# A change to a kernel

A Trainium2 kernel in raw Bass. Each change is traced through the code before it is run; then its result is given, and at the end why.

## The inputs

The reference program's inputs, by name, type and shape:

~~~text
x: float32 [6250, 256]
src: int32 [200000]
dst: int32 [200000]
edge_attr_64: float32 [200000, 64]
edge_weight: float32 [200000]
L0_gnn_weight: float32 [256, 256]
L0_gnn_attn_l: float32 [4, 64]
L0_gnn_attn_r: float32 [4, 64]
L1_gnn_ln_g: float32 [256]
L1_gnn_ln_b: float32 [256]
L1_gnn_Wq: float32 [256, 256]
L1_gnn_bq: float32 [256]
L1_gnn_Wk: float32 [256, 256]
L1_gnn_bk: float32 [256]
L1_gnn_Wv: float32 [256, 256]
L1_gnn_bv: float32 [256]
L1_gnn_Wo: float32 [256, 256]
L1_gnn_bo: float32 [256]
L1_gnn_Wdk: float32 [256, 64]
L1_gnn_bdk: float32 [256]
L1_gnn_Wdv: float32 [256, 64]
L1_gnn_bdv: float32 [256]
~~~

## The kernel

This version passes the check below. Parts that the changes do not touch are left out, as marked.

~~~python
import math
from contextlib import ExitStack
import concourse.bass as bass
from concourse import mybir
P = 128
F32 = mybir.dt.float32
F32R = mybir.dt.float32r
BF16 = mybir.dt.bfloat16
I32 = mybir.dt.int32
U32 = mybir.dt.uint32
ALU = mybir.AluOpType
ACT = mybir.ActivationFunctionType
AX = mybir.AxisListType
EPS = 1e-5
SLOPE = 0.01
CUTOFF = 5.0
H = 256
HEADS = 4
DH = H // HEADS
# ... lines 20 to 28 left out
             "tiles": (LOT, LOT), "tiles_before": (0, LOT)}
    def __init__(self, eng, name, kinds):
        self.eng, self.kinds = eng, kinds.split()
        self.now, self.next, self.after, self.now16, self.next16, self.tiles, self.tiles_before = (
            eng.alloc_register(f"{name}_{x}") if x in self.kinds else None
            for x in ("now", "next", "after", "now16", "next16", "tiles", "tiles_before"))
# ... lines 35 to 40 left out
                 "tiles": self.tiles, "tiles_before": self.tiles_before}
        return [(every[kind], kind) for kind in self.kinds]
    def tile(self, j):
        return self.eng.snap(self.tiles, min_val=LOT) + (j + 1)
# ... lines 45 to 55 left out
def gnn_kernel(nc, x, src_tiles, dst_tiles, edge_weight_tiles, src_first, dst_first, attr_groups, n_edges,
               weight, attn_l, attn_r, ln_g, ln_b, wqkv_t, bqkv, wo_t, bo, wd_t, bd, out):
    N = x.shape[0]
    BLOCKS = src_tiles.shape[1] // BLOCK_TILES
    TILES = -(-N // (P * LOT)) * LOT
    NP = TILES * P
    assert NP >= N + P, "a window that starts at the last node stays in the tables"
    LOTS = TILES // LOT
    FULL, REST = N // P, N % P
    TAB = H + 2 * HEADS
    MASKED = BLOCKS * BLOCK - n_edges
    xt_tab = nc.dram_tensor("xt_tab", (NP, TAB), F32, kind="Internal").ap()
    q_tab = nc.dram_tensor("q_tab", (NP, 2 * H), F32, kind="Internal").ap()
    kv_tab = nc.dram_tensor("kv_tab", (NP, 2 * H), F32, kind="Internal").ap()
    sum_tab = nc.dram_tensor("sum_tab", (NP, H), F32, kind="Internal").ap()
    with ExitStack() as top:
        def keep(name, shape, dt):
            return top.enter_context(nc.sbuf_tensor(name, shape, dt))
        x_sb = keep("x_sb", [P, TILES, H], F32)
# ... lines 75 to 79 left out
        bias_qkv = keep("bias_qkv", [P, 3 * H], F32)
# ... lines 81 to 84 left out
        first_idx = keep("first_idx", [P, 2, TILES], I32)
        window_f = keep("window_f", [P, BLOCKS], F32)
        walk = keep("walk", [P, 2, BLOCKS], I32)
        total = keep("total", [P, 1], I32)
        wd_hi_lo = keep("wd_hi_lo", [P, 2 * H], F32R)
        wd_bias = keep("wd_bias", [P, 2 * H], F32R)
        with nc.cleanup_on_exit(), ExitStack() as ctx:
            def sb(name, shape, dt):
                return ctx.enter_context(nc.sbuf_tensor(name, shape, dt))
            def psum(name, shape, dt):
                return ctx.enter_context(nc.psum_tensor(name, shape, dt))
            def sem(name):
                return nc.alloc_semaphore(name=name)
# ... lines 98 to 136 left out
            turned, turned_copied, projected, projected_copied, out_free = (
                sem(n) for n in ("turned", "turned_copied", "projected", "projected_copied", "out_free"))
            with nc.Block() as block:
                @block.sync
                def _(sp):
# ... lines 142 to 161 left out
                def _(pool):
# ... lines 163 to 189 left out
                    for j in range(LOT):
                        first = ((LOTS - 1) * LOT + j) * P
                        if first < N:
                            rows = min(P, N - first)
                            load(slice(first, first + rows), j, rows)
                @block.scalar
                def _(act):
# ... lines 197 to 209 left out
                    act.dma_start(bd_raw[64:65, :], bd.unsqueeze(0)).then_inc(wd_landed, 16)
                    act.dma_start(bd_raw[96:97, :], bd.unsqueeze(0)).then_inc(wd_landed, 16)
                    act.dma_start(x_sb[:, 0:FULL, :], x[0:FULL * P, :].rearrange("(i p) c -> p i c", p=P)).then_inc(x_landed, 16)
                    act.wait_ge(pad_zero, 1)
                    act.dma_start(x_sb[0:REST, FULL, :], x[FULL * P:N, :]).then_inc(x_landed, 16)
                    turn = Turns(act, "act_project", "tiles tiles_before")
                    act.sem_inc(turned_copied, LOT)
                    nc.scalar.preload_act_table(ACT.Sin)
                    with act.Fori(0, LOTS):
                        for j in range(LOT):
                            act.wait_ge(turned, turn.tile(j))
                            wait_slot(act, projected, j, turn)
                            nc.scalar.copy(x_t[:, j % 2, :], turned_ps[:, j % 2, 0:H]).then_inc(turned_copied, 1)
                        turn.step()
                    act.wait_ge(wd_landed, 64)
                    nc.scalar.copy(wd_hi_lo[:], wd_raw[:]).then_inc(wd_rounded, 1)
                    nc.scalar.copy(wd_bias[0:R, :], wd_raw[0:R, :]).then_inc(wd_rounded, 1)
                    nc.scalar.copy(wd_bias[R:P, :], bd_raw[R:P, :]).then_inc(wd_rounded, 1)
                    act.wait_ge(angle_ready, 1)
                    nc.scalar.activation(phase[:], wrapped[:], ACT.Sin, bias=half_pi[:], scale=-math.pi / CUTOFF).then_inc(sine_ready, 1)
# ... lines 230 to 232 left out
                def _(pe):
                    pe.wait_ge(ident_ready, 2)
                    turn = Turns(pe, "pe_project", "now16 tiles tiles_before")
                    pe.sem_inc(turned, LOT)
                    pe.sem_inc(projected, LOT)
                    def turn_tile(j, lands):
                        if lands:
                            pe.wait_ge(landed[j], turn.now16)
                        wait_slot(pe, turned_copied, j, turn)
                        for k in range(2):
                            last = nc.tensor.transpose(turned_ps[:, j % 2, k * P:(k + 1) * P], x_in[:, j, k * P:(k + 1) * P], ident[:])
                        last.then_inc(turned, 1)
                    def lot_products(lands):
                        turn_tile(0, lands[0])
                        for j in range(LOT):
                            if j + 1 < LOT:
                                turn_tile(j + 1, lands[j + 1])
                            pe.wait_ge(turned_copied, turn.tile(j))
# ... lines 251 to 266 left out
                def _(dve):
# ... lines 268 to 285 left out
                    nc.vector.tensor_copy(b_wide[:], ln_cols[:, 1, :].unsqueeze(2).broadcast_to([P, 2, P])).then_inc(b_ready, 1)
# ... lines 287 to 289 left out
                    nc.vector.tensor_reduce(ends[:, 1, :], by_block, AX.X, ALU.max).then_inc(ends_ready, 1)
                    then(nc.vector.tensor_reduce(ends[:, 0, :], by_block, AX.X, ALU.min))
                    nc.vector.tensor_scalar(ends[:, 0, :], ends[:, 0, :], -1.0, None, ALU.mult).then_inc(ends_ready, 1)
# ... lines 293 to 305 left out
                    nc.vector.scalar_tensor_tensor(out=wrapped[:], in0=wrapped[:], scalar=-1.0, in1=wrapped[:], op0=ALU.mult, op1=ALU.max).then_inc(angle_ready, 1)
# ... lines 307 to 309 left out
                    for k in range(2):
                        nc.vector.tensor_scalar(wqkv[:, k, :], wqkv[:, k, :], ln_cols[:, 0, k:k + 1], None, ALU.mult)
                    dve.wait_ge(all_ready, 1)
                    nc.vector.tensor_scalar(window_f[:], all_ends[:, 0, :], -1.0, None, ALU.mult)
                    then(nc.vector.tensor_tensor(spread[:], all_ends[:, 1, :], all_ends[:, 0, :], ALU.add))
# ... lines 315 to 317 left out
                    nc.vector.tensor_scalar(walk[:, 0, :], spread_i[:], 1, None, ALU.add)
                    then(nc.vector.tensor_copy(spread[:], spread_i[:]))
                    then(nc.vector.tensor_reduce(further[:], spread[:], AX.X, ALU.add))
                    nc.vector.tensor_scalar(total[:], further[:], float(BLOCKS), None, ALU.add)
                    dve.wait_ge(iota_ready, 2)
                    nc.vector.tensor_copy(steps[:], steps_i[:])
                    nc.vector.tensor_copy(iota[:], iota_i[:].unsqueeze(2).broadcast_to([P, P, GROUP]))
                    turn = Turns(dve, "dve_project", "tiles tiles_before")
# ... lines 326 to 333 left out
                    nc.vector.tensor_tensor(wd_hi_lo[R:P, :], wd_raw[R:P, :], wd_hi_lo[R:P, :], ALU.subtract)
                    nc.vector.tensor_tensor(wd_bias[96:97, :], bd_raw[96:97, :], wd_bias[96:97, :], ALU.subtract)
                    dve.wait_ge(sine_ready, 1)
                    then(nc.vector.tensor_scalar(phase[:], phase[:], -0.5, 0.5, ALU.mult, ALU.add))
                    nc.vector.tensor_tensor(cut[:], cut[:], phase[:], ALU.mult)
        layer0(nc, dict(
            x_sb=x_sb, ident=ident, wqkv=wqkv, bias_qkv=bias_qkv, first_idx=first_idx,
            xt_tab=xt_tab, q_tab=q_tab, kv_tab=kv_tab, sum_tab=sum_tab, TILES=TILES, TAB=TAB))
        edge_stage(nc, dict(
            ident_bf=ident_bf, iota=iota, steps=steps, src_tiles=src_tiles, dst_f=dst_f, cut=cut, window_f=window_f, walk=walk, total=total,
            wd_hi_lo=wd_hi_lo, wd_bias=wd_bias, q_tab=q_tab, kv_tab=kv_tab, sum_tab=sum_tab, attr_groups=attr_groups,
            NP=NP, N=N, BLOCKS=BLOCKS))
        output_stage(nc, dict(
            x_sb=x_sb, ident=ident, wo=wo, bo_rep=bo_rep, sum_tab=sum_tab, out=out, TILES=TILES, LOTS=LOTS, N=N))
def wait_slot(eng, group, j, turn):
    if j >= 2:
        eng.wait_ge(group, turn.tile(j - 2))
    else:
        eng.wait_ge(group, turn.tile_before(LOT - 2 + j))
class Scope:
    def __init__(self, nc, ctx, prefix):
        self.nc, self.ctx, self.prefix = nc, ctx, prefix
    def sb(self, name, shape, dt):
        return self.ctx.enter_context(self.nc.sbuf_tensor(self.prefix + name, shape, dt))
    def psum(self, name, shape, dt):
        return self.ctx.enter_context(self.nc.psum_tensor(self.prefix + name, shape, dt))
    def sem(self, name):
        return self.nc.alloc_semaphore(name=self.prefix + name)
    def sems(self, name, n):
        return [self.sem(f"{name}{j}") for j in range(n)]
def layer0(nc, shared):
# ... lines 365 to 372 stand in the diff
    with nc.cleanup_on_exit(), ExitStack() as ctx:
        scope = Scope(nc, ctx, "l0_")
        sb, psum, sem, sems = scope.sb, scope.psum, scope.sem, scope.sems
        by_src = sb("by_src", [P, RING, TAB], F32)
        by_dst = sb("by_dst", [P, RING, TAB], F32)
        score = sb("score", [P, 2, C, HEADS], F32)
        leaky = sb("leaky", [P, 2, C, HEADS], F32)
        top_score = sb("top_score", [P, 2, C], F32)
        prob = sb("prob", [P, 2, C, HEADS], F32)
        total = sb("total", [P, 2, C], F32)
# ... lines 383 to 436 stand in the diff
                for k in range(TILES // LOT):
# ... lines 438 to 450 stand in the diff
                def turn_tile(t):
                    pe.wait_ge(normed_ready, t + 1)
                    if t >= 2:
                        pe.wait_ge(turned_copied, t - 1)
                    for k in range(2):
                        last = nc.tensor.transpose(turned_ps[:, t % 2, k * P:(k + 1) * P], normed[:, t % RING, k * P:(k + 1) * P], ident[:])
                    last.then_inc(turned, 1)
                turn_tile(0)
                turn_tile(1)
                pe.wait_ge(rows_ready, 1)
                for t in range(TILES):
                    if t + 2 < TILES:
# ... lines 463 to 477 stand in the diff
                    last.then_inc(kv_done, 1)
            @block.scalar
            def _(act):
                def copy_turned(t):
                    act.wait_ge(turned, t + 1)
                    if t >= SLOTS:
# ... lines 484 to 646 stand in the diff
                dve.wait_ge(rows_zero, 1)
# ... lines 648 to 678 stand in the diff
        self.eng, self.kinds = eng, kinds.split()
        self.cur, self.prev, self.prev2, self.now16, self.next16, self.now32, self.late32 = (
            eng.alloc_register(f"{name}_{x}") if x in self.kinds else None
            for x in ("cur", "prev", "prev2", "now16", "next16", "now32", "late32"))
        for register, kind in self.registers():
            eng.reg_mov(register, self.KINDS[kind][0])
    def registers(self):
        every = {"cur": self.cur, "prev": self.prev, "prev2": self.prev2, "now16": self.now16, "next16": self.next16,
                 "now32": self.now32, "late32": self.late32}
        return [(every[kind], kind) for kind in self.kinds]
    def of(self, c, lag):
        return self.cur if c >= lag else self.prev
    def of_last(self, c, lag):
        assert c >= lag
        return self.prev
    def before(self, c, lag):
        return self.prev if c >= lag else self.prev2
# ... lines 696 to 698 left out
def edge_stage(nc, shared):
    ident_bf, iota, steps, src_tiles, dst_f, cut, window_f, walk, total, wd_hi_lo, wd_bias = (
        shared[n] for n in ("ident_bf", "iota", "steps", "src_tiles", "dst_f", "cut", "window_f", "walk", "total", "wd_hi_lo", "wd_bias"))
    q_tab, kv_tab, sum_tab, attr_groups, NP, N, BLOCKS = (
        shared[n] for n in ("q_tab", "kv_tab", "sum_tab", "attr_groups", "NP", "N", "BLOCKS"))
    G = GROUP
    GROUPS = BLOCK_TILES // G
    HALF = BLOCK_TILES // 2
    with nc.cleanup_on_exit(), ExitStack() as ctx:
        scope = Scope(nc, ctx, "e_")
        sb, psum, sem, sems = scope.sb, scope.psum, scope.sem, scope.sems
# ... lines 710 to 727 left out
        q_ps = psum("q_ps", [P, G, H], F32)
        hot_ps = psum("hot_ps", [P, 2 * G, P], BF16)
        sum_ps = psum("sum_ps", [P, 2 * H], F32)
        attr_landed, idx_landed, q_landed = sems("attr_landed", GROUPS), sems("idx_landed", 2), sem("q_landed")
        kv_landed = [sems(f"kv_landed{i}_", 2) for i in range(GROUPS)]
        stored, prior_landed, all_stored = sem("stored"), sem("prior_landed"), sem("all_stored")
        high_ready, low_ready, hot_ready, turned, hot_t_ready = (
            sems(n, GROUPS) for n in ("high_ready", "low_ready", "hot_ready", "turned", "hot_t_ready"))
        gate_done, silu_ready, q_done, gated_ready, dotted, weighed_ready = (
            [sems(f"{n}{i}_", 2) for i in range(GROUPS)]
            for n in ("gate_done", "silu_ready", "q_done", "gated_ready", "dotted", "weighed_ready"))
        silu_dot_ready, attn_ready, summed = (sems(n, GROUPS) for n in ("silu_dot_ready", "attn_ready", "summed"))
        place_ready, cut_ready, sums_ready = sem("place_ready"), sem("cut_ready"), sem("sums_ready")
        go, ones_step, pool_ready, dve_ready = sem("go"), sem("ones_step"), sem("pool_ready"), sem("dve_ready")
# ... lines 742 to 755 left out
        with nc.Block() as block:
            @block.sync
            def _(sp):
# ... lines 759 to 768 left out
                def load_idx(half, t):
                    sp.wait_ge(go, 1)
                    sp.wait_ge(gated_ready[2 * half + 1][1], visit.prev)
                    sp.dma_start(idx[:, half * HALF:(half + 1) * HALF],
                                 src_tiles[:, bass.ds(t * BLOCK_TILES + half * HALF, HALF)]).then_inc(idx_landed[half], 16)
                def rows_of(register):
                    row = nc.s_assert_within(sp.snap(register), 0, NP - P,
# ... lines 776 to 787 left out
                with sp.Fori(0, BLOCKS) as t:
                    n = visits(sp, t)
                    node = sp.value_load(walk[0:1, 1, bass.ds(t, 1)], min_val=0, max_val=N - 1)
                    with sp.Fori(0, n) as r:
# ... lines 792 to 797 left out
                        sp.wait_ge(q_done[GROUPS - 1][1], visit.prev)
                        sp.dma_start(q_win[:].bitcast(F32), q_tab[bass.ds(window_row(sp, node, r), P), :]).then_inc(q_landed, 16)
# ... lines 800 to 811 left out
            def _(pool):
                visit = Visits(pool, "pool_e", "now16")
                pool.sem_inc(go, 1)
                def gather(k):
                    pool.indirect_dma_start(kv[:, k, :], None, kv_tab,
                                            bass.IndirectOffsetOnAxis(ap=idx[:, k:k + 1], axis=0)).then_inc(kv_landed[k // G][k % G // 2], 16)
# ... lines 818 to 836 left out
            def _(pe):
# ... lines 838 to 901 left out
            def _(act):
# ... lines 903 to 921 left out
                def weigh(c):
                    s = slot(c, 3)
                    act.wait_ge(attn_ready[s], visit.of(c, 3))
                    if c == 0:
                        act.wait_ge(summed[GROUPS - 1], visit.prev2)
                    else:
                        act.wait_ge(summed[c - 1], visit.prev)
                    for k in range(G):
                        last = nc.scalar.activation(weighed_hot[:, s % 2, k, :], hot[:, s, :, k], ACT.Copy, scale=attn[:, s * G + k:s * G + k + 1])
                        if k % 2:
                            last.then_inc(weighed_ready[s][k // 2], 1)
# ... lines 933 to 954 left out
            def _(dve):
# ... lines 956 to 978 left out
                def dot_rows(c, p):
# ... lines 980 to 983 left out
                    for k in (2 * p, 2 * p + 1):
                        rows = gated[:, s * G + k, 0:H]
# ... lines 986 to 1045 left out
def output_stage(nc, shared):
    x_sb, ident, wo, bo_rep, sum_tab, out, TILES, LOTS, N = (
        shared[n] for n in ("x_sb", "ident", "wo", "bo_rep", "sum_tab", "out", "TILES", "LOTS", "N"))
    with nc.cleanup_on_exit(), ExitStack() as ctx:
        scope = Scope(nc, ctx, "o_")
        sb, psum, sem, sems = scope.sb, scope.psum, scope.sem, scope.sems
        sums = sb("sums", [P, LOT, H], F32)
        sums_t = sb("sums_t", [P, 2, 2 * P], F32)
        summed = sb("summed", [P, LOT, H], F32)
        stats = sb("stats", [P, LOT, 6], F32)
        mean_var = sb("mean_var", [P, LOT, 2], F32)
        padded_var = sb("padded_var", [P, LOT], F32)
        inverse = sb("inverse", [P, LOT], F32)
        rstd = sb("rstd", [P, LOT], F32)
        shift = sb("shift", [P, LOT], F32)
# ... lines 1061 to 1064 left out
        turned, turned_copied, done, biased, sum_ready, stat_ready, result_ready, result_free = (
            sem(n) for n in ("turned", "turned_copied", "done", "biased", "sum_ready", "stat_ready", "result_ready", "result_free"))
        var_ready, padded, inverse_ready, rstd_ready, shift_ready = (
            sem(n) for n in ("var_ready", "padded", "inverse_ready", "rstd_ready", "shift_ready"))
        with nc.Block() as block:
            @block.sync
            def _(sp):
# ... lines 1072 to 1080 left out
            def _(pool):
# ... lines 1082 to 1100 left out
                for j in range(LOT):
                    first = ((LOTS - 1) * LOT + j) * P
                    if first < N:
                        rows = min(P, N - first)
# ... lines 1105 to 1109 left out
            def _(pe):
# ... lines 1111 to 1132 left out
            def _(act):
# ... lines 1134 to 1142 left out
                def root():
                    act.wait_ge(inverse_ready, turn.next)
                    nc.scalar.activation(rstd[:], inverse[:], ACT.Sqrt).then_inc(rstd_ready, 1)
                def norm(j):
                    act.wait_ge(shift_ready, turn.now)
                    act.wait_ge(result_free, turn.tile_before(j))
                    nc.scalar.activation(result[:, j, :], summed[:, j, :], ACT.Identity, bias=shift[:, j:j + 1],
                                         scale=rstd[:, j:j + 1]).then_inc(result_ready, 1)
# ... lines 1151 to 1208 left out
    tiles = -(-n_nodes // (P * LOT)) * LOT
# ... lines 1210 to 1212 left out
        last = values[n_edges - BLOCK:].reshape(1, BLOCK_TILES, P)
# ... lines 1214 to 1217 left out
        last = values[n_edges - BLOCK:].reshape(-1, SPAN, R)
# ... lines 1219 to 1243 left out
~~~

## The check

Each version is built for the chip and then run in the instruction-level simulator with its race detector on. The run must end, and the outputs must be finite and agree with the reference within bounds. A version can fail by a data race, a semaphore race, a deadlock, NaN or inf, wrong values, a read of memory that it has not written, or a refusal by the build. The simulator fills memory that was never written with NaN and refuses most reads of bytes that still belong to an earlier tile. The race detector takes semaphore waits and drains, with what follows from them, as order. Queue order serves between TensorE's matmuls and transposes, except in the row-tile case below; on another engine it does not order a compute instruction's write after an earlier compute instruction's read, whatever the distance. It also counts as data races, when nothing orders them, two engines on one PSUM bank and 32-partition quadrant, reads included; two matmuls from different row tiles of one tiling mode into one bank and quadrant; and two Pool instructions in which different Q7 cores both read or both write the same 16 partitions, the cores being counted from each operand's start partition. A wait on an engine's compute instruction covers its earlier compute instructions. Most reads of SBUF or PSUM bytes last written under another tensor's name are refused, padding included.

## Change 1, to the kernel above

~~~diff
--- before.py
+++ after.py
@@ -365,8 +365,14 @@
     x_sb, ident, wqkv, bias_qkv, first_idx = (shared[n] for n in ("x_sb", "ident", "wqkv", "bias_qkv", "first_idx"))
     xt_tab, q_tab, kv_tab, sum_tab, TILES, TAB = (shared[n] for n in ("xt_tab", "q_tab", "kv_tab", "sum_tab", "TILES", "TAB"))
     C = 5
-    CHUNKS = TILES // C
+    SIZES = (2, 3) + (C,) * (TILES // C - 1)
+    CHUNKS = len(SIZES)
+    STARTS = [sum(SIZES[:g]) for g in range(CHUNKS)]
+    assert sum(SIZES) == TILES
+    CHUNK_OF = [g for g in range(CHUNKS) for _ in range(SIZES[g])]
+    LANDED = [16 * sum(SIZES[g % 3:g + 1:3]) for g in range(CHUNKS)]
     RING = 2 * C
+    OUT = 6
     SLOTS = 3
     LOW_ROW = 32
     BIAS_ROWS = 64
@@ -383,54 +389,70 @@
         inverted_total = sb("inverted_total", [P, 2, C], F32)
         alpha = sb("alpha", [P, 2, C, HEADS], F32)
         weighed = sb("weighed", [P, 3, H], F32)
+        halved = sb("halved", [P, 3, 2 * DH], F32)
         mixed = sb("mixed", [P, 3, DH], F32)
         summed = sb("summed", [P, RING, H], F32)
-        stats = sb("stats", [P, 2, RING, 6], F32)
-        mean_var = sb("mean_var", [P, 2, 2, C, 2], F32)
-        padded_var = sb("padded_var", [P, 2, 2, C], F32)
-        inverse = sb("inverse", [P, 2, 2, C], F32)
-        rstd = sb("rstd", [P, 2, 2, C], F32)
-        shift = sb("shift", [P, 2, 2, C], F32)
+        stats = sb("stats", [P, RING, 6], F32)
+        mean_var = sb("mean_var", [P, CHUNKS, C, 2], F32)
+        padded_var = sb("padded_var", [P, CHUNKS, C], F32)
+        unit_var = sb("unit_var", [P, CHUNKS, C], F32)
+        padded_unit = sb("padded_unit", [P, CHUNKS, C], F32)
+        unit_inverse = sb("unit_inverse", [P, CHUNKS, C], F32)
+        inverse = sb("inverse", [P, CHUNKS, 2, C], F32)
+        rstd = sb("rstd", [P, CHUNKS, 2, C], F32)
+        shift = sb("shift", [P, CHUNKS, 2, C], F32)
         normed = sb("normed", [P, RING, H], F32)
         normed_t = sb("normed_t", [P, SLOTS, 2 * P], F32)
-        q_out = sb("q_out", [P, RING, 2 * H], F32R)
-        kv_out = sb("kv_out", [P, RING, 2 * H], F32)
-        bias_rows = sb("bias_rows", [BIAS_ROWS, 3 * H], F32R)
+        q_full = sb("q_full", [P, OUT, H], F32)
+        q_out = sb("q_out", [P, OUT, 2 * H], F32R)
+        kv_out = sb("kv_out", [P, OUT, 2 * H], F32)
+        bias_rows = sb("bias_rows", [BIAS_ROWS, 2 * H], F32R)
         ones_rows = sb("ones_rows", [BIAS_ROWS, P], F32R)
         zeros = sb("zeros", [P, H], F32)
         turned_ps = psum("turned_ps", [P, 2, 512], F32)
         q_ps = psum("q_ps", [P, SLOTS, 512], F32)
         kv_ps = psum("kv_ps", [P, SLOTS, 2 * H], F32)
-        src_landed, dst_landed = sems("src_landed", 2), sems("dst_landed", 2)
+        src_landed, dst_landed = sems("src_landed", 3), sems("dst_landed", 3)
         scored, leaked, topped, centred, exped, totalled, inverted, alpha_ready = (
             sem(n) for n in ("scored", "leaked", "topped", "centred", "exped", "totalled", "inverted", "alpha_ready"))
-        weighed_ready, mixed_ready, sum_ready, x1_ready, normed_ready = (
-            sem(n) for n in ("weighed", "mixed", "sum", "x1", "normed_ready"))
-        stat_ready, var_ready, padded, inverse_ready, rstd_ready, shift_ready = (
-            sems(n, 2) for n in ("stat", "var_ready", "padded", "inverse_ready", "rstd_ready", "shift_ready"))
-        turned, turned_copied, q_done, kv_done, q_high, q_low, kv_copied = (
-            sem(n) for n in ("turned", "turned_copied", "q_done", "kv_done", "q_high", "q_low", "kv_copied"))
-        q_stored, kv_stored = sems("q_stored", RING), sems("kv_stored", RING)
+        weighed_ready, halved_ready, mixed_ready, sum_ready, x1_ready, normed_ready = (
+            sem(n) for n in ("weighed", "halved", "mixed", "sum", "x1", "normed_ready"))
+        stat_ready, var_ready, padded, first_inverse, unit_ready, unit_padded, unit_inverted, inverse_ready, rstd_ready, shift_ready = (
+            sem(n) for n in ("stat", "var_ready", "padded", "first_inverse", "unit_ready", "unit_padded", "unit_inverted", "inverse_ready",
+                             "rstd_ready", "shift_ready"))
+        turned, turned_copied, q_done, q_biased, kv_done, q_high, q_low, kv_copied = (
+            sem(n) for n in ("turned", "turned_copied", "q_done", "q_biased", "kv_done", "q_high", "q_low", "kv_copied"))
+        q_stored, kv_stored = sems("q_stored", OUT), sems("kv_stored", OUT)
         zero_ready, sums_zeroed, rows_zero, rows_high, rows_ready = (
             sem(n) for n in ("zero_ready", "sums_zeroed", "rows_zero", "rows_high", "rows_ready"))
         def chunk(g):
-            return range(g * C, (g + 1) * C)
+            return range(STARTS[g], STARTS[g] + SIZES[g]) if 0 <= g < CHUNKS else range(0)
         def rows(t):
             return slice(t * P, (t + 1) * P)
         with nc.Block() as block:
             @block.gpsimd
             def _(pool):
+                def first_norm(g):
+                    pool.wait_ge(shift_ready, g + 1)
+                    for i, t in enumerate(chunk(g)):
+                        nc.gpsimd.tensor_scalar(x_sb[:, t, :], summed[:, t % RING, :], rstd[:, g, 0, i:i + 1], shift[:, g, 0, i:i + 1],
+                                                ALU.mult, ALU.add).then_inc(x1_ready, 1)
                 for g in range(CHUNKS):
-                    if g >= 2:
-                        pool.wait_ge(scored, g - 1)
+                    last = chunk(g)[-1]
+                    if last >= RING:
+                        pool.wait_ge(scored, CHUNK_OF[last - RING] + 1)
                     for t in chunk(g):
                         pool.indirect_dma_start(by_src[:, t % RING, :], None, xt_tab,
-                                                bass.IndirectOffsetOnAxis(ap=first_idx[:, 0, t:t + 1], axis=0)).then_inc(src_landed[g % 2], 16)
+                                                bass.IndirectOffsetOnAxis(ap=first_idx[:, 0, t:t + 1], axis=0)).then_inc(src_landed[g % 3], 16)
                     for t in chunk(g):
                         if t >= RING:
                             pool.wait_ge(weighed_ready, t - RING + 1)
                         pool.indirect_dma_start(by_dst[:, t % RING, :], None, xt_tab,
-                                                bass.IndirectOffsetOnAxis(ap=first_idx[:, 1, t:t + 1], axis=0)).then_inc(dst_landed[g % 2], 16)
+                                                bass.IndirectOffsetOnAxis(ap=first_idx[:, 1, t:t + 1], axis=0)).then_inc(dst_landed[g % 3], 16)
+                    if g >= 2:
+                        first_norm(g - 2)
+                first_norm(CHUNKS - 2)
+                first_norm(CHUNKS - 1)
             @block.sync
             def _(sp):
                 sp.wait_ge(zero_ready, 1)
@@ -438,13 +460,13 @@
                     sp.dma_start(sum_tab[k * LOT * P:(k + 1) * LOT * P, :].rearrange("(i p) c -> p i c", p=P),
                                  zeros[:].unsqueeze(1).broadcast_to([P, LOT, H])).then_inc(sums_zeroed, 16)
                 for t in range(TILES):
+                    sp.wait_ge(kv_copied, t + 1)
+                    sp.dma_start(kv_tab[rows(t), :], kv_out[:, t % OUT, :]).then_inc(kv_stored[t % OUT], 16)
                     sp.wait_ge(q_low, t + 1)
-                    sp.dma_start(q_tab[rows(t), :], q_out[:, t % RING, :].bitcast(F32)).then_inc(q_stored[t % RING], 16)
-                    sp.wait_ge(kv_copied, t + 1)
-                    sp.dma_start(kv_tab[rows(t), :], kv_out[:, t % RING, :]).then_inc(kv_stored[t % RING], 16)
-                for s in range(RING):
-                    sp.wait_ge(q_stored[s], 16 * (TILES // RING))
-                    sp.wait_ge(kv_stored[s], 16 * (TILES // RING))
+                    sp.dma_start(q_tab[rows(t), :], q_out[:, t % OUT, :].bitcast(F32)).then_inc(q_stored[t % OUT], 16)
+                for s in range(OUT):
+                    sp.wait_ge(q_stored[s], 16 * len(range(s, TILES, OUT)))
+                    sp.wait_ge(kv_stored[s], 16 * len(range(s, TILES, OUT)))
                 sp.wait_ge(sums_zeroed, 16 * (TILES // LOT))
             @block.tensor
             def _(pe):
@@ -463,15 +485,14 @@
                         turn_tile(t + 2)
                     pe.wait_ge(turned_copied, t + 1)
                     if t >= SLOTS:
-                        pe.wait_ge(q_low, t - SLOTS + 1)
-                    nc.tensor.matmul(q_ps[:, t % SLOTS, 0:H], ones_rows[:], bias_rows[:, 0:H], start=True, stop=False)
+                        pe.wait_ge(q_biased, t - SLOTS + 1)
                     for k in range(2):
                         last = nc.tensor.matmul(q_ps[:, t % SLOTS, 0:H], normed_t[:, t % SLOTS, k * P:(k + 1) * P], wqkv[:, k, 0:H],
-                                                start=False, stop=(k == 1))
+                                                start=(k == 0), stop=(k == 1))
                     last.then_inc(q_done, 1)
                     if t >= SLOTS:
                         pe.wait_ge(kv_copied, t - SLOTS + 1)
-                    nc.tensor.matmul(kv_ps[:, t % SLOTS, :], ones_rows[:], bias_rows[:, H:3 * H], start=True, stop=False)
+                    nc.tensor.matmul(kv_ps[:, t % SLOTS, :], ones_rows[:], bias_rows[:], start=True, stop=False)
                     for k in range(2):
                         last = nc.tensor.matmul(kv_ps[:, t % SLOTS, :], normed_t[:, t % SLOTS, k * P:(k + 1) * P], wqkv[:, k, H:3 * H],
                                                 start=False, stop=(k == 1))
@@ -484,163 +505,163 @@
                         act.wait_ge(kv_done, t - SLOTS + 1)
                     nc.scalar.copy(normed_t[:, t % SLOTS, :], turned_ps[:, t % 2, 0:H]).then_inc(turned_copied, 1)
                 def round_q(t):
-                    act.wait_ge(q_done, t + 1)
-                    if t >= RING:
-                        act.wait_ge(q_stored[t % RING], 16 * (t // RING))
-                    nc.scalar.copy(q_out[:, t % RING, 0:H], q_ps[:, t % SLOTS, 0:H]).then_inc(q_high, 1)
+                    act.wait_ge(q_biased, t + 1)
+                    if t >= OUT:
+                        act.wait_ge(q_stored[t % OUT], 16 * (t // OUT))
+                    nc.scalar.copy(q_out[:, t % OUT, 0:H], q_full[:, t % OUT, :]).then_inc(q_high, 1)
                 def copy_kv(t):
                     act.wait_ge(kv_done, t + 1)
-                    if t >= RING:
-                        act.wait_ge(kv_stored[t % RING], 16 * (t // RING))
-                    nc.scalar.copy(kv_out[:, t % RING, :], kv_ps[:, t % SLOTS, :]).then_inc(kv_copied, 1)
+                    if t >= OUT:
+                        act.wait_ge(kv_stored[t % OUT], 16 * (t // OUT))
+                    nc.scalar.copy(kv_out[:, t % OUT, :], kv_ps[:, t % SLOTS, :]).then_inc(kv_copied, 1)
                 def evacuate(t):
                     if 0 <= t < TILES:
                         copy_turned(t)
                     if 0 <= t - 2 < TILES:
-                        round_q(t - 2)
                         copy_kv(t - 2)
+                    if 0 <= t - 3 < TILES:
+                        round_q(t - 3)
                 def probabilities(g):
                     act.wait_ge(centred, g + 1)
                     if g >= 2:
                         act.wait_ge(alpha_ready, g - 1)
-                    nc.scalar.activation(prob[:, g % 2, :, :], score[:, g % 2, :, :], ACT.Exp).then_inc(exped, 1)
-                def root(norm, g):
-                    act.wait_ge(inverse_ready[norm], g + 1)
-                    nc.scalar.activation(rstd[:, norm, g % 2, :], inverse[:, norm, g % 2, :], ACT.Sqrt).then_inc(rstd_ready[norm], 1)
-                def first_norm(g, i):
-                    t = g * C + i
+                    nc.scalar.activation(prob[:, g % 2, 0:SIZES[g], :], score[:, g % 2, 0:SIZES[g], :], ACT.Exp).then_inc(exped, 1)
+                def root(g):
+                    act.wait_ge(inverse_ready, g + 1)
+                    nc.scalar.activation(rstd[:, g, :, 0:SIZES[g]], inverse[:, g, :, 0:SIZES[g]], ACT.Sqrt).then_inc(rstd_ready, 1)
+                def second_norm(g, i):
+                    t = STARTS[g] + i
                     if i == 0:
-                        act.wait_ge(shift_ready[0], g + 1)
-                    nc.scalar.activation(x_sb[:, t, :], summed[:, t % RING, :], ACT.Identity,
-                                         bias=shift[:, 0, g % 2, i:i + 1], scale=rstd[:, 0, g % 2, i:i + 1]).then_inc(x1_ready, 1)
-                def second_norm(g, i):
-                    t = g * C + i
-                    if i == 0:
-                        act.wait_ge(shift_ready[1], g + 1)
+                        act.wait_ge(shift_ready, g + 1)
                     if t >= RING:
                         act.wait_ge(turned, t - RING + 1)
-                    nc.scalar.activation(normed[:, t % RING, :], x_sb[:, t, :], ACT.Identity,
-                                         bias=shift[:, 1, g % 2, i:i + 1], scale=rstd[:, 1, g % 2, i:i + 1]).then_inc(normed_ready, 1)
+                    nc.scalar.activation(normed[:, t % RING, :], summed[:, t % RING, :], ACT.Identity,
+                                         bias=shift[:, g, 1, i:i + 1], scale=rstd[:, g, 1, i:i + 1]).then_inc(normed_ready, 1)
                 act.wait_ge(rows_zero, 1)
                 for row in (0, LOW_ROW):
-                    last = nc.scalar.copy(bias_rows[row:row + 1, :], bias_qkv[row:row + 1, :])
+                    last = nc.scalar.copy(bias_rows[row:row + 1, :], bias_qkv[row:row + 1, H:3 * H])
                 last.then_inc(rows_high, 1)
-                for g in range(CHUNKS + 2):
-                    first = (g - 2) * C
+                for g in range(CHUNKS + 1):
+                    leaving = list(chunk(g - 1))
+                    for t in leaving[0:1]:
+                        evacuate(t)
                     if g < CHUNKS:
                         probabilities(g)
-                    evacuate(first)
-                    if 0 <= g - 1 < CHUNKS:
-                        root(1, g - 1)
-                        for i in range(C):
-                            second_norm(g - 1, i)
-                            if i == 2:
-                                evacuate(first + 1)
+                    for t in leaving[1:3]:
+                        evacuate(t)
+                    if g < CHUNKS:
+                        root(g)
+                        for i in range(SIZES[g]):
+                            second_norm(g, i)
+                            if i % 2:
+                                for t in leaving[3 + i // 2:4 + i // 2]:
+                                    evacuate(t)
                     else:
-                        evacuate(first + 1)
-                    evacuate(first + 2)
-                    evacuate(first + 3)
-                    if g < CHUNKS:
-                        root(0, g)
-                        for i in range(C):
-                            first_norm(g, i)
-                            if i == 2:
-                                evacuate(first + 4)
-                    else:
-                        evacuate(first + 4)
-                evacuate(TILES)
-                evacuate(TILES + 1)
+                        for t in leaving[3:]:
+                            evacuate(t)
+                for t in range(TILES, TILES + 3):
+                    evacuate(t)
             @block.vector
             def _(dve):
+                def add_bias(t):
+                    if 0 <= t < TILES:
+                        dve.wait_ge(q_done, t + 1)
+                        if t >= OUT:
+                            dve.wait_ge(q_low, t - OUT + 1)
+                        nc.vector.tensor_tensor(q_full[:, t % OUT, :], q_ps[:, t % SLOTS, 0:H], bias_qkv[:, 0:H], ALU.add).then_inc(q_biased, 1)
                 def low_q(t):
                     if 0 <= t < TILES:
                         dve.wait_ge(q_high, t + 1)
-                        nc.vector.tensor_tensor(q_out[:, t % RING, H:2 * H], q_ps[:, t % SLOTS, 0:H], q_out[:, t % RING, 0:H], ALU.subtract).then_inc(q_low, 1)
+                        nc.vector.tensor_tensor(q_out[:, t % OUT, H:2 * H], q_full[:, t % OUT, :], q_out[:, t % OUT, 0:H], ALU.subtract).then_inc(q_low, 1)
+                def queries(tiles):
+                    for t in tiles:
+                        add_bias(t - 2)
+                        low_q(t - 4)
                 def scores(g):
-                    s = g % 2
-                    dve.wait_ge(src_landed[s], 16 * C * (g // 2 + 1))
-                    dve.wait_ge(dst_landed[s], 16 * C * (g // 2 + 1))
-                    ring = slice(s * C, (s + 1) * C)
+                    s, n = g % 2, SIZES[g]
+                    dve.wait_ge(src_landed[g % 3], LANDED[g])
+                    dve.wait_ge(dst_landed[g % 3], LANDED[g])
+                    first = STARTS[g] % RING
+                    ring = slice(first, first + n)
                     if g >= 2:
                         dve.wait_ge(exped, g - 1)
-                    nc.vector.tensor_tensor(score[:, s, :, :], by_src[:, ring, H:H + HEADS], by_dst[:, ring, H + HEADS:], ALU.add).then_inc(scored, 1)
+                    nc.vector.tensor_tensor(score[:, s, 0:n, :], by_src[:, ring, H:H + HEADS], by_dst[:, ring, H + HEADS:], ALU.add).then_inc(scored, 1)
                     dve.wait_ge(scored, g + 1)
-                    nc.vector.scalar_tensor_tensor(out=leaky[:, s, :, :], in0=score[:, s, :, :], scalar=SLOPE, in1=score[:, s, :, :],
+                    nc.vector.scalar_tensor_tensor(out=leaky[:, s, 0:n, :], in0=score[:, s, 0:n, :], scalar=SLOPE, in1=score[:, s, 0:n, :],
                                                    op0=ALU.mult, op1=ALU.max).then_inc(leaked, 1)
                 def centre(g):
-                    s = g % 2
+                    s, n = g % 2, SIZES[g]
                     dve.wait_ge(leaked, g + 1)
-                    nc.vector.tensor_reduce(top_score[:, s, :], leaky[:, s, :, :], AX.X, ALU.max).then_inc(topped, 1)
+                    nc.vector.tensor_reduce(top_score[:, s, 0:n], leaky[:, s, 0:n, :], AX.X, ALU.max).then_inc(topped, 1)
                     dve.wait_ge(topped, g + 1)
-                    nc.vector.tensor_tensor(score[:, s, :, :], leaky[:, s, :, :], top_score[:, s, :].unsqueeze(2).broadcast_to([P, C, HEADS]),
+                    nc.vector.tensor_tensor(score[:, s, 0:n, :], leaky[:, s, 0:n, :], top_score[:, s, 0:n].unsqueeze(2).broadcast_to([P, n, HEADS]),
                                             ALU.subtract).then_inc(centred, 1)
                 def alphas(g):
-                    s = g % 2
+                    s, n = g % 2, SIZES[g]
                     dve.wait_ge(exped, g + 1)
-                    nc.vector.tensor_reduce(total[:, s, :], prob[:, s, :, :], AX.X, ALU.add).then_inc(totalled, 1)
+                    nc.vector.tensor_reduce(total[:, s, 0:n], prob[:, s, 0:n, :], AX.X, ALU.add).then_inc(totalled, 1)
                     dve.wait_ge(totalled, g + 1)
-                    nc.vector.reciprocal(inverted_total[:, s, :], total[:, s, :]).then_inc(inverted, 1)
+                    nc.vector.reciprocal(inverted_total[:, s, 0:n], total[:, s, 0:n]).then_inc(inverted, 1)
                     dve.wait_ge(inverted, g + 1)
-                    nc.vector.tensor_tensor(alpha[:, s, :, :], prob[:, s, :, :], inverted_total[:, s, :].unsqueeze(2).broadcast_to([P, C, HEADS]),
+                    nc.vector.tensor_tensor(alpha[:, s, 0:n, :], prob[:, s, 0:n, :], inverted_total[:, s, 0:n].unsqueeze(2).broadcast_to([P, n, HEADS]),
                                             ALU.mult).then_inc(alpha_ready, 1)
-                def weigh(g, i):
-                    t = g * C + i
-                    if i == 0:
-                        dve.wait_ge(alpha_ready, g + 1)
-                    nc.vector.tensor_tensor(weighed[:, t % 3, :].rearrange("p (h d) -> p h d", h=HEADS),
-                                            by_dst[:, t % RING, 0:H].rearrange("p (h d) -> p h d", h=HEADS),
-                                            alpha[:, g % 2, i, :].unsqueeze(2).broadcast_to([P, HEADS, DH]), ALU.mult).then_inc(weighed_ready, 1)
                 def mix(g, meanwhile):
-                    for i in range(C + 4):
-                        if i < C:
-                            weigh(g, i)
-                        if 0 <= i - 1 < C:
-                            t = g * C + i - 1
+                    n = SIZES[g]
+                    for i in range(n + 5):
+                        if i < n:
+                            t = STARTS[g] + i
+                            if i == 0:
+                                dve.wait_ge(alpha_ready, g + 1)
+                            nc.vector.tensor_tensor(weighed[:, t % 3, :].rearrange("p (h d) -> p h d", h=HEADS),
+                                                    by_dst[:, t % RING, 0:H].rearrange("p (h d) -> p h d", h=HEADS),
+                                                    alpha[:, g % 2, i, :].unsqueeze(2).broadcast_to([P, HEADS, DH]), ALU.mult).then_inc(weighed_ready, 1)
+                        if 0 <= i - 1 < n:
+                            t = STARTS[g] + i - 1
                             dve.wait_ge(weighed_ready, t + 1)
-                            nc.vector.tensor_reduce(mixed[:, t % 3, :], weighed[:, t % 3, :].rearrange("p (h d) -> p d h", h=HEADS), AX.X, ALU.add).then_inc(mixed_ready, 1)
-                        if 0 <= i - 2 < C:
-                            t = g * C + i - 2
+                            nc.vector.tensor_tensor(halved[:, t % 3, :], weighed[:, t % 3, 0:2 * DH], weighed[:, t % 3, 2 * DH:], ALU.add).then_inc(halved_ready, 1)
+                        if 0 <= i - 2 < n:
+                            t = STARTS[g] + i - 2
+                            dve.wait_ge(halved_ready, t + 1)
+                            nc.vector.tensor_tensor(mixed[:, t % 3, :], halved[:, t % 3, 0:DH], halved[:, t % 3, DH:], ALU.add).then_inc(mixed_ready, 1)
+                        if 0 <= i - 3 < n:
+                            t = STARTS[g] + i - 3
                             dve.wait_ge(mixed_ready, t + 1)
                             if t >= RING:
                                 dve.wait_ge(x1_ready, t - RING + 1)
+                                dve.wait_ge(normed_ready, t - RING + 1)
                             nc.vector.tensor_tensor(summed[:, t % RING, :].rearrange("p (h d) -> p h d", h=HEADS),
                                                     x_sb[:, t, :].rearrange("p (h d) -> p h d", h=HEADS),
                                                     mixed[:, t % 3, :].unsqueeze(1).broadcast_to([P, HEADS, DH]), ALU.add).then_inc(sum_ready, 1)
-                        if 0 <= i - 3 < C:
-                            t = g * C + i - 3
+                        if 0 <= i - 4 < n:
+                            t = STARTS[g] + i - 4
                             dve.wait_ge(sum_ready, t + 1)
-                            nc.vector.bn_stats(stats[:, 0, t % RING, :], summed[:, t % RING, :]).then_inc(stat_ready[0], 1)
-                        if 0 <= i - 4 < C:
-                            gather_stats(0, g, i - 4)
-                        if i in meanwhile:
-                            low_q(meanwhile[i])
-                def gather_stats(norm, g, i):
-                    t = g * C + i
-                    dve.wait_ge(stat_ready[norm], t + 1)
-                    last = nc.vector.bn_aggr(mean_var[:, norm, g % 2, i, :], stats[:, norm, t % RING, :])
-                    if i == C - 1:
-                        last.then_inc(var_ready[norm], 1)
-                def invert(norm, g):
-                    s = g % 2
-                    dve.wait_ge(var_ready[norm], g + 1)
-                    nc.vector.tensor_scalar(padded_var[:, norm, s, :], mean_var[:, norm, s, :, 1], EPS, None, ALU.add).then_inc(padded[norm], 1)
-                    dve.wait_ge(padded[norm], g + 1)
-                    if g >= 2:
-                        dve.wait_ge(rstd_ready[norm], g - 1)
-                    nc.vector.reciprocal(inverse[:, norm, s, :], padded_var[:, norm, s, :]).then_inc(inverse_ready[norm], 1)
-                def shifts(norm, g):
-                    s = g % 2
-                    dve.wait_ge(rstd_ready[norm], g + 1)
-                    nc.vector.scalar_tensor_tensor(out=shift[:, norm, s, :], in0=mean_var[:, norm, s, :, 0], scalar=-1.0, in1=rstd[:, norm, s, :],
-                                                   op0=ALU.mult, op1=ALU.mult).then_inc(shift_ready[norm], 1)
-                def second_stats(g):
-                    for i in range(C + 1):
-                        if i < C:
-                            t = g * C + i
-                            dve.wait_ge(x1_ready, t + 1)
-                            nc.vector.bn_stats(stats[:, 1, t % RING, :], x_sb[:, t, :]).then_inc(stat_ready[1], 1)
-                        if i >= 1:
-                            gather_stats(1, g, i - 1)
+                            nc.vector.bn_stats(stats[:, t % RING, :], summed[:, t % RING, :]).then_inc(stat_ready, 1)
+                        if 0 <= i - 5 < n:
+                            t = STARTS[g] + i - 5
+                            dve.wait_ge(stat_ready, t + 1)
+                            last = nc.vector.bn_aggr(mean_var[:, g, i - 5, :], stats[:, t % RING, :])
+                        if i in (2, 5):
+                            queries(meanwhile[i // 3:i // 3 + 1])
+                    last.then_inc(var_ready, 1)
+                def invert(g):
+                    n = SIZES[g]
+                    dve.wait_ge(var_ready, g + 1)
+                    nc.vector.tensor_scalar(padded_var[:, g, 0:n], mean_var[:, g, 0:n, 1], EPS, None, ALU.add).then_inc(padded, 1)
+                    dve.wait_ge(padded, g + 1)
+                    nc.vector.reciprocal(inverse[:, g, 0, 0:n], padded_var[:, g, 0:n]).then_inc(first_inverse, 1)
+                    dve.wait_ge(first_inverse, g + 1)
+                    nc.vector.tensor_tensor(unit_var[:, g, 0:n], mean_var[:, g, 0:n, 1], inverse[:, g, 0, 0:n], ALU.mult).then_inc(unit_ready, 1)
+                    dve.wait_ge(unit_ready, g + 1)
+                    nc.vector.tensor_scalar(padded_unit[:, g, 0:n], unit_var[:, g, 0:n], EPS, None, ALU.add).then_inc(unit_padded, 1)
+                    dve.wait_ge(unit_padded, g + 1)
+                    nc.vector.reciprocal(unit_inverse[:, g, 0:n], padded_unit[:, g, 0:n]).then_inc(unit_inverted, 1)
+                    dve.wait_ge(unit_inverted, g + 1)
+                    nc.vector.tensor_tensor(inverse[:, g, 1, 0:n], inverse[:, g, 0, 0:n], unit_inverse[:, g, 0:n], ALU.mult).then_inc(inverse_ready, 1)
+                def shifts(g):
+                    n = SIZES[g]
+                    dve.wait_ge(rstd_ready, g + 1)
+                    nc.vector.scalar_tensor_tensor(out=shift[:, g, :, 0:n], in0=mean_var[:, g, 0:n, 0].unsqueeze(1).broadcast_to([P, 2, n]), scalar=-1.0,
+                                                   in1=rstd[:, g, :, 0:n], op0=ALU.mult, op1=ALU.mult).then_inc(shift_ready, 1)
                 nc.vector.memset(zeros[:], 0.0).then_inc(zero_ready, 1)
                 nc.vector.memset(bias_rows[:].bitcast(F32), 0.0)
                 nc.vector.memset(ones_rows[:].bitcast(F32), 0.0).then_inc(rows_zero, 1)
@@ -648,31 +669,28 @@
                 for row in (0, LOW_ROW):
                     nc.vector.memset(ones_rows[row:row + 1, :].bitcast(F32), 1.0)
                 dve.wait_ge(rows_high, 1)
-                nc.vector.tensor_tensor(bias_rows[LOW_ROW:LOW_ROW + 1, :], bias_qkv[LOW_ROW:LOW_ROW + 1, :], bias_rows[LOW_ROW:LOW_ROW + 1, :],
+                nc.vector.tensor_tensor(bias_rows[LOW_ROW:LOW_ROW + 1, :], bias_qkv[LOW_ROW:LOW_ROW + 1, H:3 * H], bias_rows[LOW_ROW:LOW_ROW + 1, :],
                                         ALU.subtract).then_inc(rows_ready, 1)
-                for g in range(CHUNKS + 2):
-                    first = (g - 2) * C
+                late = []
+                for g in range(CHUNKS + 1):
+                    leaving = list(chunk(g - 1))
                     if g < CHUNKS:
                         scores(g)
                         centre(g)
-                    low_q(first - 3)
-                    if 0 <= g - 1 < CHUNKS:
-                        second_stats(g - 1)
-                        invert(1, g - 1)
-                    low_q(first - 2)
+                    queries(late)
+                    late = leaving[4:]
                     if g < CHUNKS:
                         alphas(g)
-                    if 0 <= g - 1 < CHUNKS:
-                        shifts(1, g - 1)
+                    queries(leaving[0:1])
                     if g < CHUNKS:
-                        mix(g, {2: first - 1, 5: first, 7: first + 1})
-                        invert(0, g)
-                        shifts(0, g)
+                        mix(g, leaving[1:3])
+                        invert(g)
+                        shifts(g)
                     else:
-                        for t in (first - 1, first, first + 1):
-                            low_q(t)
-                for t in range(TILES - 3, TILES):
-                    low_q(t)
+                        queries(leaving[1:3])
+                    queries(leaving[3:4])
+                queries(late)
+                queries(range(TILES, TILES + 4))
 class Visits:
     KINDS = {"cur": (3, 1), "prev": (2, 1), "prev2": (1, 1), "now16": (16, 16), "next16": (32, 16), "now32": (32, 32), "late32": (16, 32)}
     def __init__(self, eng, name, kinds):
~~~

### Trace

1. Hunks, in order.
   - Constants: `SIZES = (2, 3) + (C,)*...`, with `STARTS`, `CHUNK_OF`, `LANDED` and `OUT = 6`.
   - Buffers: `halved`, `q_full`, `unit_*` are new. Norm arrays are per `CHUNKS`, `q_out`/`kv_out` have 6 slots, and `bias_rows` is 2H wide. The landing semaphores become 3.
   - Pool: `first_norm` moves here from ScalarE, and the gather waits are rewritten.
   - SP: the kv store comes before the q store, modulo `OUT`.
   - PE: the q bias matmul is gone, and q banks wait on `q_biased`.
   - ScalarE: `round_q` reads `q_full`, lagging 3; one `root` per chunk; `second_norm` reads `summed`.
   - VectorE: `add_bias`, `queries`, a halving tree in `mix`, an analytic second variance.

2. Chunk tables. Chunks are tiles 0-1, 2-4, 5-9, 10-14, and so on. The sum is 5 + 5(TILES/5 - 1) = TILES. `ring` slices are 0:2, 2:5, 5:10, 0:5; none wraps.
   `LANDED`: g=0 is 32, g=1 is 48, g=2 is 80, g=3 is 16*(2+5)=112, matching chunks 0 and 3 on semaphore 0.

3. Can chunk g+3's gathers satisfy chunk g's landing wait? For g+3=3, last=14 and `CHUNK_OF[4]`=1, so Pool waits `scored >= 2`. VectorE has passed `scores(0)` by then. For g+3=6 (tiles 25-29), 29-10=19 is chunk 4, so the wait is `scored >= 5`, past chunk 3's waits. Both landing semaphores are ordered. The same wait frees `by_src`; `by_dst` also waits `weighed_ready >= t-9`.

4. Pool order: gather g, then `first_norm(g-2)`. Could `mix(g)` wait on x1 that Pool has not reached? `mix(3)`, t=10..14, needs `x1_ready` 1..5, which is chunks 0 and 1. Pool issues `first_norm(1)` after gather 3, which needs weighed 1..5 from `mix(0)` and `mix(1)`. No cycle. At the end, `first_norm(CHUNKS-2)` and `(CHUNKS-1)` run, so each tile gets one increment in order.

5. `first_norm` operands: SBUF fp32 with [P,1] scalars, all from partition 0, so no Q7 core mixing. It reads `summed`, written before `shift_ready`, and overwrites `x_sb[:, t]`, whose VectorE reader is the sum instruction, also before `shift_ready`. `second_norm` now reads `summed`, so it no longer touches `x_sb`. Reuse of `summed` waits on both `x1_ready` and `normed_ready` at t-9.

6. `mix` pipeline, three slots each. `weighed` index k is rewritten at trip k. Its old reader, `halved` k-3, ran at trip k-2 and was waited on at trip k-1 by `dve.wait_ge(halved_ready, t + 1)`. `halved` k is rewritten at trip k+1; reader `mixed` k-3 was waited on at trip k by the sum. `mixed` k is rewritten at trip k+2; the reader sum k-3 was waited on at trip k+1 by `bn_stats`. `stats` reuse lies behind a later `sum_ready` wait on the same engine, which covers the old `bn_aggr`. With n=2, trips are 0..6, both `queries` points (2 and 5) occur, and `last` is the final `bn_aggr`.
   Heads: 0,1 plus 2,3, then the two halves; this is the head sum.

7. Arithmetic of the second norm. The first norm has mean 0 and variance v/(v+eps). `unit_var` is v*inverse, then eps and a reciprocal, and the product of the inverses goes through Sqrt. shift = -mean*rstd for both rows, shapes [P,2,n]. That equals norming the normed row. For v=0 the values are 1e10 and rstd 1e5, finite. Each link waits on its own semaphore; the per-chunk slots are never reused. `root` reads only `0:SIZES[g]`, written in both rows.

8. q path. PE writes a q bank with start on k=0 after `q_biased >= t-2`. VectorE alone reads it in `add_bias`, one PSUM and one SBUF input, which is legal. Does ScalarE still read `q_ps`? `round_q` reads `q_full[:, t % OUT, :]`, so no. kv banks belong to PE and ScalarE behind `kv_copied`; `bias_rows[:]` is 512 wide, matching one bank. Banks are 2+3+3=8, unchanged.
   `q_full` slot t waits `q_low >= t-5`; that low step had itself waited on `q_high`, so ScalarE's old read is ordered. `q_out` waits `q_stored` 16*(t//6): t=6 is 16, t=12 is 32.

9. `bias_qkv[:, 0:H]` is now read on all 128 partitions, where rows 0 and 32 used to be enough. Its final writer is in lines left out. The printed `b_wide` broadcasts b to [P,2,P], which suggests a product replicated on all partitions; the tensor is declared [P, 3H]. No printed line shows it part-filled.

10. Deadlock between ScalarE and VectorE, middle trip with leaving T0..T4.
   - ScalarE `evacuate(T0)` needs `q_biased` for T0-3. VectorE gives it in `queries(late)`, after `centre(g)` and before `alphas(g)`. Its matmul needs normed T0-1 and the copy of T0-3, both past.
   - `probabilities(g)` then frees `alphas(g)`. `queries(T0)` biases T0-2; mix trip 2 biases T0-1 and lows T0-3, rounded in `evacuate(T0)`.
   - Trip 5 biases T0 and lows T0-2, rounded in `evacuate(T1)`, which needs only bias T0-2. `evacuate(T2)` rounds T0-1, biased at trip 2. `root(g)` follows, then `shifts`.
   - `queries(T3)` biases T1; `evacuate(T3)` and `(T4)` round T0 and T1. Closed.
   - Stores: copying kv T0-2 needs store T0-8, behind SP's wait for low T0-9, already past.

11. First trips. At g=1, tiles 0 and 1 are only turned. At g=2, `evacuate(3)` rounds tile 0, biased in `queries(2)` after `alphas(2)`; ScalarE has by then issued `probabilities(2)`. `evacuate(4)` rounds tile 1, biased at mix trip 2. At g=3, `late` is empty, but tile 2 was biased at trip 5 of g=2, so `evacuate(5)` proceeds.
   Last: `evacuate(TILES+2)` rounds the final tile, `queries(TILES+1)` biases it, and `queries(TILES+3)` lows it. SP's final counts use `len(range(s, TILES, OUT))`, right when 6 does not divide TILES.

12. `normed` reuse waits `turned >= t-9`; `normed_t` waits `kv_done`, which covers the q products issued before it on PE. `prob` waits `alpha_ready`, `score` waits `exped`. Space: the two output rings give back 16 KiB, against 6 KiB for `q_full`, 1.5 KiB for `halved` and small norm arrays.

13. Weighing up: waits, slots, counts and algebra close on printed lines. The riskiest new access is Pool's write of `x_sb` and read of `summed`, closed by `pool.wait_ge(shift_ready, g + 1)` and by the `x1_ready` wait before `summed` is reused. What remains is the full-height read of `bias_qkv`, whose final writer is unprinted. The forecast is a pass.

Verdict before the run: it passes the check (chance of passing: 88 in 100).

### Result

The version passed the check.

## Why change 1 passed

A near version failed with a semaphore race:

~~~text
SemaphoreRace: DVE (I-2993) waits for semaphore $100 l0_src_landed0 >= 32, which can be met by Pool (I-1165) (incremented it to 16), Pool (I-1168) (incremented it to 32) and also by Pool (I-1204) (incremented it to 96), Pool (I-1207) (incremented it to 112): on hardware the wait may pass after either.
~~~

From that version to this one (the hunks that bear on the fault; 5 others are left out):

~~~diff
--- before.py
+++ after.py
@@ -371,5 +371,5 @@
     assert sum(SIZES) == TILES
     CHUNK_OF = [g for g in range(CHUNKS) for _ in range(SIZES[g])]
-    LANDED = [16 * sum(SIZES[g % 2:g + 1:2]) for g in range(CHUNKS)]
+    LANDED = [16 * sum(SIZES[g % 3:g + 1:3]) for g in range(CHUNKS)]
     RING = 2 * C
     OUT = 6
@@ -413,5 +413,5 @@
         q_ps = psum("q_ps", [P, SLOTS, 512], F32)
         kv_ps = psum("kv_ps", [P, SLOTS, 2 * H], F32)
-        src_landed, dst_landed = sems("src_landed", 2), sems("dst_landed", 2)
+        src_landed, dst_landed = sems("src_landed", 3), sems("dst_landed", 3)
         scored, leaked, topped, centred, exped, totalled, inverted, alpha_ready = (
             sem(n) for n in ("scored", "leaked", "topped", "centred", "exped", "totalled", "inverted", "alpha_ready"))
@@ -444,10 +444,10 @@
                     for t in chunk(g):
                         pool.indirect_dma_start(by_src[:, t % RING, :], None, xt_tab,
-                                                bass.IndirectOffsetOnAxis(ap=first_idx[:, 0, t:t + 1], axis=0)).then_inc(src_landed[g % 2], 16)
+                                                bass.IndirectOffsetOnAxis(ap=first_idx[:, 0, t:t + 1], axis=0)).then_inc(src_landed[g % 3], 16)
                     for t in chunk(g):
                         if t >= RING:
                             pool.wait_ge(weighed_ready, t - RING + 1)
                         pool.indirect_dma_start(by_dst[:, t % RING, :], None, xt_tab,
-                                                bass.IndirectOffsetOnAxis(ap=first_idx[:, 1, t:t + 1], axis=0)).then_inc(dst_landed[g % 2], 16)
+                                                bass.IndirectOffsetOnAxis(ap=first_idx[:, 1, t:t + 1], axis=0)).then_inc(dst_landed[g % 3], 16)
                     if g >= 2:
                         first_norm(g - 2)
@@ -580,6 +580,6 @@
                 def scores(g):
                     s, n = g % 2, SIZES[g]
-                    dve.wait_ge(src_landed[s], LANDED[g])
-                    dve.wait_ge(dst_landed[s], LANDED[g])
+                    dve.wait_ge(src_landed[g % 3], LANDED[g])
+                    dve.wait_ge(dst_landed[g % 3], LANDED[g])
                     first = STARTS[g] % RING
                     ring = slice(first, first + n)
~~~

The landing counts could most easily have broken. Chunks are 2, 3, 5, 5, ... tiles, and Pool's guard is `if last >= RING:` with `RING` 10. Chunks 0 to 2 end at tiles 1, 4 and 9, so their source gathers go out with no wait.

The near version used `src_landed[g % 2]`, so chunks 0 and 2 shared `l0_src_landed0`. Chunk 0 waits for 16*2 = 32. Chunk 2's five gathers raise the count to 112, and the message's 96 and 112 are its fourth and fifth. Nothing orders them after VectorE's `>= 32`, nor after the two increments that this wait counts, so other gathers' increments can meet it. The DMA page of the Trainium skill warns that a count shared by DMAs in flight can pass before the earlier one has landed.

With `src_landed[g % 3]`, the next user of chunk 0's semaphore is chunk 3, ending at tile 14. Its gathers stand behind `pool.wait_ge(scored, CHUNK_OF[last - RING] + 1)`, which is `scored >= 2`; VectorE raises it only after chunk 0's landing waits. Chunk 4 waits for 3, and chunk 6 for 5.

The kernel before the change was safe with two semaphores, because `if g >= 2:` with `pool.wait_ge(scored, g - 1)` held chunk 2 until chunk 0 was scored. The deciding rule is the message's, and the skill page supports it.

On a chip. No chip run of this version is shown, and a pass in the simulator leaves that open.

The trace in hindsight. The forecast was right. Step 3 decided it: it tied the reuse of a landing semaphore to the `scored` waits, and its values 2 for chunk 3 and 5 for chunk 6 recount correctly. It did not say why three semaphores are needed, namely that chunk 2 has no wait.

The `LANDED` values 32, 48, 80 and 112, the `mix` trips, the query lags and the space figures in steps 2, 6, 10 and 12 recount as stated.

Step 9 rested on left-out lines, with `b_wide` as a hint; the pass settles that `bias_qkv` holds valid values on every partition in this run.

To carry over. When chunks become uneven or a gather's guard changes from a chunk count to a ring test, list the chunks that now issue with no wait, and check that no two of them share a landing semaphore on which an earlier, smaller count is waited for.
